# A change to a kernel

A Trainium2 kernel in raw Bass for eight cores. Each change is traced through the code before it is run; then its result is given, and at the end why.

## The inputs

From the reference program:

~~~python
kernel_name = 'mk_sandwich_d1_jaxref_2048_3e9a0f'
def setup_inputs(seed: int = 0):
    np.random.seed(seed)
    _w = jnp.asarray
    def _L0_attn_setup():
        import jax, jax.numpy as jnp
        import numpy as np
        B, T, D_MODEL = (4, 2048, 2048)
        NUM_HEADS, HEAD_SIZE = (16, 128)
        MODEL_SIZE = 2048
        key = jax.random.key(seed)
        ks = jax.random.split(key, 9)
        s = 0.02 / np.sqrt(D_MODEL)
        so = 0.02 / np.sqrt(NUM_HEADS * HEAD_SIZE)
        return {'query': jax.random.normal(ks[0], (B, T, D_MODEL), jnp.float32), 'w_q': jax.random.normal(ks[1], (D_MODEL, NUM_HEADS * HEAD_SIZE), jnp.float32) * s, 'b_q': jnp.zeros((NUM_HEADS * HEAD_SIZE,), jnp.float32), 'w_k': jax.random.normal(ks[2], (D_MODEL, NUM_HEADS * HEAD_SIZE), jnp.float32) * s, 'b_k': jnp.zeros((NUM_HEADS * HEAD_SIZE,), jnp.float32), 'w_v': jax.random.normal(ks[3], (D_MODEL, NUM_HEADS * HEAD_SIZE), jnp.float32) * s, 'b_v': jnp.zeros((NUM_HEADS * HEAD_SIZE,), jnp.float32), 'w_o': jax.random.normal(ks[4], (NUM_HEADS * HEAD_SIZE, MODEL_SIZE), jnp.float32) * so, 'b_o': jnp.zeros((MODEL_SIZE,), jnp.float32)}
    _L0_attn_in = _L0_attn_setup()
    def _L0_ffn_setup():
        import jax, jax.numpy as jnp
        import numpy as np
        ZERO_POINT = 128.0
        def _dequant(wq, scale):
            return (wq.astype(jnp.float32) - ZERO_POINT) * scale[:, None]
        key = jax.random.key(seed)
        ks = jax.random.split(key, 7)
        H, I = (2048, 8192)
        B, S = (2, 2048)
        hidden_state = jax.random.normal(ks[0], (B, S, H), dtype=jnp.float32)
        gate_w = jax.random.randint(ks[1], (I, H), 0, 256, dtype=jnp.int32)
        up_w = jax.random.randint(ks[2], (I, H), 0, 256, dtype=jnp.int32)
        down_w = jax.random.randint(ks[3], (H, I), 0, 256, dtype=jnp.int32)
        gate_scale = jax.random.uniform(ks[4], (I,), dtype=jnp.float32) * 0.02
        up_scale = jax.random.uniform(ks[5], (I,), dtype=jnp.float32) * 0.02
        down_scale = jax.random.uniform(ks[6], (H,), dtype=jnp.float32) * 0.02
        return {'hidden_state': hidden_state, 'gate_w': gate_w, 'gate_scale': gate_scale, 'up_w': up_w, 'up_scale': up_scale, 'down_w': down_w, 'down_scale': down_scale}
    _L0_ffn_in = _L0_ffn_setup()
    _d = {
        "L0_attn_query": _L0_attn_in["query"],
        "L0_attn_w_q": _L0_attn_in["w_q"],
        "L0_attn_b_q": _L0_attn_in["b_q"],
        "L0_attn_w_k": _L0_attn_in["w_k"],
        "L0_attn_b_k": _L0_attn_in["b_k"],
        "L0_attn_w_v": _L0_attn_in["w_v"],
        "L0_attn_b_v": _L0_attn_in["b_v"],
        "L0_attn_w_o": _L0_attn_in["w_o"],
        "L0_attn_b_o": _L0_attn_in["b_o"],
        "L0_ffn_gate_w": _L0_ffn_in["gate_w"],
        "L0_ffn_gate_scale": _L0_ffn_in["gate_scale"],
        "L0_ffn_up_w": _L0_ffn_in["up_w"],
        "L0_ffn_up_scale": _L0_ffn_in["up_scale"],
        "L0_ffn_down_w": _L0_ffn_in["down_w"],
        "L0_ffn_down_scale": _L0_ffn_in["down_scale"],
    }
    _x0 = _d["L0_attn_query"]
    _d["L0_attn_query"] = jax.random.normal(jax.random.fold_in(jax.random.key(seed), 1), (8, 4096, 2048), dtype=_x0.dtype)
    del _x0
    return _d
~~~

## The kernel

This version passes the check below. Parts that the changes do not touch are left out, as marked.

~~~python
import numpy as np
from contextlib import ExitStack
import concourse.bass as bass
import concourse.mybir as mybir
from concourse.bass_utils import run_bass_kernel_spmd
F32 = mybir.dt.float32
BF16 = mybir.dt.bfloat16
I32 = mybir.dt.int32
AF = mybir.ActivationFunctionType
ALU = mybir.AluOpType
AX = mybir.AxisListType
T = 4096
D = 2048
NH = 16
FF = 8192
NC = D // 128
NI = FF // 128
NG = T // 512
NT = T // 128
NS = NH * NG
EPS = 1e-5
QSCALE = float(1.0 / np.sqrt(128.0))
SHIFT = 35.0
NCONV = 384
NB = 8
LN_EXP = "natural_log_exp_and_others"
def units(s):
    return 2 * (s % NG) + 2 if 0 <= s < NS else 0
UBASE = [0]
# ... lines 30 to 108 stand in the diff
    bv_h = dram("bv", [128, NH], F32, "ExternalInput")
    bo_h = dram("bo", [D], F32, "ExternalInput")
    wgi_h = dram("wg", [NI, 128, NC, 128], I32, "ExternalInput")
    wui_h = dram("wu", [NI, 128, NC, 128], I32, "ExternalInput")
    wdi_h = dram("wd", [4, 16, 128, 4, 512], I32, "ExternalInput")
# ... lines 114 to 134 left out
    with ctx:
# ... lines 136 to 141 left out
        XT = region(131072)
        KV = region(20480)
        QB = region(3072)
        VB = region(2048)
        WB = region(16384)
        ST = region(12288)
        CV = region(4096)
# ... lines 149 to 153 left out
        OB = region(2048)
        SQ = region(2048)
        def sb(name, free, dt, at):
            return nc.alloc_sbuf_tensor_at(name, [128] + list(free), dt, offset=at)
        def small(name, n, dt=F32):
            size = n * (2 if dt == BF16 else 4)
            return sb(name, [n], dt, region((size + 31) // 32 * 32))
        xT = [sb(f"xT{g}", [NC, 512], BF16, XT + 16384 * g) for g in range(NG)]
        kb = [sb(f"k{i}", [512], BF16, KV + 1024 * i) for i in range(10)]
        vb = [sb(f"v{i}", [512], BF16, KV + 1024 * (19 - i)) for i in range(10)]
        qb = [sb(f"q{i}", [512], BF16, QB + 1024 * i) for i in range(3)]
# ... lines 165 to 170 left out
        hi_t = sb("lhi", [512], BF16, HL)
        lo_t = sb("llo", [512], BF16, HL + 1024)
        oraw = sb("oraw", [512], F32, OR)
        lr = sb("lr", [512], F32, LR)
# ... lines 175 to 181 stand in the diff
        og = [sb(f"og{i}", [NH, 512], BF16, XT + 65536 + 16384 * i) for i in range(2)]
        bo_t = sb("bo_t", [D], F32, XT + 98304)
        xr = [sb(f"xr{i}", [D], F32, XT + 98304 + 8192 * (1 + i)) for i in range(2)]
        osb = [sb("osb0", [D], F32, XT + 98304 + 24576), sb("osb1", [D], F32, KV)]
        x1t = [sb(f"x1t{i}", [D], F32, KV + 8192 * (1 + i)) for i in range(2)]
# ... lines 187 to 193 stand in the diff
        XB = [PB, KV + 32768]
        xb = [sb(f"xb{i}", [4, NC, 128], BF16, XB[i]) for i in range(2)]
        xs = [[sb(f"xs{i}{j}", [D], F32, XB[i] + 8192 * j) for j in range(2)]
# ... lines 197 to 204 left out
        ident = small("ident", 128, BF16)
        mask2 = small("mask2", 256, BF16)
        ones = small("ones", 128, BF16)
# ... lines 208 to 210 left out
        zero_t = small("zero_t", 1)
        bq_t = small("bq_t", NH)
        bk_t = small("bk_t", NH)
        bv_t = small("bv_t", NH)
# ... lines 215 to 221 stand in the diff
        mv = [sc[:, 2 * n:2 * n + 2] for n in range(4)]
# ... lines 223 to 229 stand in the diff
        ps_r = [E(nc.psum_tensor(f"ps_r{n}", [128, 512], F32)) for n in range(2)]
        bank = [ps_s[0][:, 0:512], ps_s[0][:, 512:1024],
                ps_s[1][:, 0:512], ps_s[1][:, 512:1024],
                ps_o[:], ps_m[:], ps_r[0][:], ps_r[1][:]]
        ps_mb = ps_m[:].bitcast(BF16)
        ps_rb = [ps_r[n][:].bitcast(BF16) for n in range(2)]
        def sem(name):
            return E(nc.semaphore(name))
        const = sem("const")
        io_rdy = sem("io_rdy")
        cst_ld = sem("cst_ld")
        pe_s, pe_pv, pe_it, pe_ms = sem("pe_s"), sem("pe_pv"), sem("pe_it"), sem("pe_ms")
        pe_w, pe_tr = sem("pe_w"), sem("pe_tr")
        pe_g, pe_u, pe_d = sem("pe_g"), sem("pe_u"), sem("pe_d")
        ac_exp, ac_ev, ac_or, ac_vt = sem("ac_exp"), sem("ac_ev"), sem("ac_or"), sem("ac_vt")
        ac_sl, ac_sq, ac_ln, ac_lr = sem("ac_sl"), sem("ac_sq"), sem("ac_ln"), sem("ac_lr")
        ac_rl, ac_rs, ac_xn, ac_cv = sem("ac_rl"), sem("ac_rs"), sem("ac_xn"), sem("ac_cv")
# ... lines 247 to 259 stand in the diff
        o_st = [sem(f"o_st{n}") for n in range(2)]
        wo_ld = sem("wo_ld")
        og_ld = [sem(f"og_ld{n}") for n in range(2)]
        bo_ld = sem("bo_ld")
        xr_ld = [sem(f"xr_ld{n}") for n in range(2)]
        x1_st = [sem(f"x1_st{n}") for n in range(2)]
        x2_st = [sem(f"x2_st{n}") for n in range(2)]
        wgu_ld = [sem(f"wgu_ld{n}") for n in range(6)]
        wd_ld = [sem(f"wd_ld{n}") for n in range(8)]
        ds_ld = sem("ds_ld")
        xb_ld = [sem(f"xb_ld{n}") for n in range(2)]
        xs_ld = [sem(f"xs_ld{n}") for n in range(4)]
        out_st = [sem(f"out_st{n}") for n in range(4)]
        block = E(nc.Block())
# ... lines 274 to 280 stand in the diff
            return 2 * ((b + tt // 2) % 2) + tt % 2
        XS_USE = {}
        for b_ in range(NB):
# ... lines 284 to 289 left out
        def _(t):
            def score(u, s, n):
                g = s % NG
# ... lines 293 to 299 stand in the diff
                def key(kt):
                    return kb[(k0 + kt // 4) % 10][:, kt % 4 * 128:kt % 4 * 128 + 128]
                if n < 2 * g:
                    for j in range(2):
                        ins = t.matmul(dst[:, 512 * j:512 * j + 512], lhsT=key(2 * n + j),
                                       rhs=q[:], start=True, stop=True)
                elif n == 2 * g:
# ... lines 307 to 310 left out
                    ins = t.matmul(dst[:, 640:1024], lhsT=key(4 * g + 1),
                                   rhs=q[:, 128:512], start=True, stop=True)
                else:
                    ins = t.matmul(dst[:, 0:256], lhsT=key(4 * g + 2), rhs=q[:, 256:512],
                                   start=True, stop=True)
                ins.then_inc(pe_s, 1)
            def pv(u, s, n):
                g = s % NG
                k0 = s - g
                if n < 2 * g:
                    t.wait_ge(ac_exp, u + 1)
# ... lines 322 to 330 left out
                if n < 2 * g:
                    for j in range(2):
                        ins = t.matmul(ps_o[:], lhsT=val(2 * n + j),
                                       rhs=p[:, 512 * j:512 * j + 512],
                                       start=(n == 0 and j == 0), stop=False)
                elif n == 2 * g:
# ... lines 337 to 340 left out
                    ins = t.matmul(ps_o[:, 128:512], lhsT=val(4 * g + 1),
                                   rhs=p[:, 640:1024], start=False, stop=False)
                else:
# ... lines 344 to 400 stand in the diff
                    ins.then_inc(pe_ms, 1)
                elif kind == "L":
                    misc_free(f)
                    t.wait_ge(dv_hl, f[1] + 1)
                    t.matmul(ps_m[:], lhsT=ones[:], rhs=hi_t[:], start=True, stop=False)
# ... lines 406 to 420 stand in the diff
                for n, sl in enumerate(SLOTS[s]):
                    attn = 0 <= s < NS
                    if attn:
                        u = UBASE[s] + n
# ... lines 425 to 462 left out
            for b in range(NB):
# ... lines 464 to 487 left out
                for c in range(4):
                    bk4 = bset(b + c + 1)
                    for icq in range(16):
                        di = (4 * b + c) * 16 + icq
                        t.wait_ge(wd_ld[di % 8], 16 * (di // 8 + 1))
                        for kk in range(4):
# ... lines 494 to 496 left out
                            for tt in range(4):
                                if ic == 0:
# ... lines 499 to 504 left out
                                    else:
                                        t.wait_ge(ac_tr, 2 * NT)
                                ins = t.matmul(bk4[tt],
# ... lines 508 to 510 left out
                        ins.then_inc(pe_d, 1)
        @block.scalar
        def _(a):
            def rstd(n, c, seen):
                a.wait_ge(dv_ag, seen)
                a.activation(out=rs_c[c], in_=mv[c][:, 1:2], func=AF.Ln, bias=eps_t[:],
                             scale=1.0).then_inc(ac_rl, 1)
                a.wait_ge(ac_rl, n)
                a.activation(out=rs_c[c], in_=rs_c[c], func=AF.Exp, bias=zero_t[:],
                             scale=-0.5).then_inc(ac_rs, 1)
            def ln_rstd(i):
                if i >= 2:
                    a.wait_ge(ac_xn, i - 1)
                rstd(i + 1, i % 2, i + 1)
# ... lines 525 to 534 stand in the diff
                a.wait_ge(pe_s, u + 1)
                if u >= 3:
                    a.wait_ge(pe_pv, u - 2)
                    a.wait_ge(dv_l, u - 2)
                if n == 0:
# ... lines 540 to 546 stand in the diff
                    a.wait_ge(dv_ob, s)
                a.copy(out=oraw[:], in_=ps_o[:]).then_inc(ac_or, 1)
            def filler(f):
                kind = f[0]
# ... lines 551 to 566 stand in the diff
                        j = ITEM[f[:2]]
                        a.wait_ge(pe_it, j + 1)
# ... lines 569 to 575 stand in the diff
                        elif kind == "K":
                            a.activation(out=kb[p % 10][:], in_=src, func=AF.Identity,
                                         bias=bk_t[:, h:h + 1], scale=1.0
                                         ).then_inc(ac_ev, 1)
                        else:
                            a.activation(out=vT[p % 2][:], in_=src, func=AF.Identity,
                                         bias=bv_t[:, h:h + 1], scale=1.0
                                         ).then_inc(ac_ev, 1)
                elif kind == "VT":
# ... lines 585 to 590 stand in the diff
                    a.wait_ge(ac_sl, q + 1)
                    a.activation(out=bb_c, in_=bb_c, func=AF.Exp, bias=zero_t[:],
                                 scale=0.5).then_inc(ac_sq, 1)
                elif kind == "L":
                    s = f[1]
                    a.wait_ge(pe_ms, MISC[f] + 1)
                    a.activation(out=lr[:], in_=ps_m[:], func=AF.Ln, bias=zero_t[:],
                                 scale=1.0).then_inc(ac_ln, 1)
                    a.wait_ge(ac_ln, s + 1)
                    a.activation(out=lr[:], in_=lr[:], func=AF.Exp, bias=zero_t[:],
                                 scale=-1.0).then_inc(ac_lr, 1)
                elif kind == "CV" and f[1] % 2 == 0:
# ... lines 603 to 606 left out
                    a.activation(out=cvt[0][:], in_=stg[k % 3][:], func=AF.Copy,
                                 bias=-128.0, scale=1.0).then_inc(ac_cv, 1)
# ... lines 609 to 673 left out
            for b in range(NB):
                bk4 = bset(b)
                for ic in range(NI):
# ... lines 677 to 680 left out
                    a.activation(out=sg[ic % 2][:], in_=bk4[2 * (ic % 2)], func=AF.Silu,
                                 bias=zero_t[:], scale=gs_t[:, ic:ic + 1]
# ... lines 683 to 690 left out
            block_rstd(NB - 1)
            for tt in range(4):
                block_norm(NB - 1, tt)
# ... lines 694 to 705 stand in the diff
            def nmr(n, c):
                v.wait_ge(ac_rs, n)
                v.scalar_tensor_tensor(out=nm_c[c], in0=mv[c][:, 0:1], scalar=-1.0,
                                       in1=rs_c[c], op0=ALU.mult, op1=ALU.mult
                                       ).then_inc(dv_nm, 1)
            def row_sum(u, s, n):
# ... lines 712 to 715 left out
                if n < 2 * g:
                    v.wait_ge(ac_exp, u + 1)
# ... lines 718 to 723 left out
                elif n == 2 * g:
# ... lines 725 to 738 left out
                    v.tensor_tensor(out=acc[:, 896:1024], in0=acc[:, 896:1024],
                                    in1=p[:, 512:640], op=ALU.add).then_inc(dv_l, 1)
                else:
                    v.wait_ge(dv_mk, 2 * s + 2)
                    v.wait_ge(dv_l, u)
                    v.tensor_tensor(out=acc[:, 256:512], in0=acc[:, 256:512],
                                    in1=p[:, 0:256], op=ALU.add).then_inc(dv_l, 1)
            def row_fold(s):
                v.wait_ge(dv_l, UBASE[s + 1])
                v.tensor_tensor(out=acc[:, 0:512], in0=acc[:, 0:512],
                                in1=acc[:, 512:1024], op=ALU.add).then_inc(dv_t, 1)
                v.wait_ge(dv_t, 3 * s + 2)
                if s >= 1:
                    v.wait_ge(pe_ms, MISC[("L", s - 1)] + 1)
# ... lines 753 to 756 left out
            def mask(u, s, n):
                p = pb[u % 3]
                v.wait_ge(ac_exp, u + 1)
                if n == 2 * (s % NG):
                    v.tensor_tensor(out=p[:, 512:768], in0=p[:, 512:768], in1=mask2[:],
                                    op=ALU.mult)
                v.tensor_tensor(out=p[:, 0:128], in0=p[:, 0:128], in1=mask2[:, 0:128],
# ... lines 764 to 770 stand in the diff
                v.wait_ge(ac_or, s + 1)
                if s >= 2:
# ... lines 773 to 779 stand in the diff
                    if half == 0:
# ... lines 781 to 838 stand in the diff
                    v.wait_ge(c_ld[k % 3], 16 * (k // 3 + 1))
                    if k >= 3:
                        v.wait_ge(c_st[1], 16 * (k // 2))
# ... lines 842 to 852 left out
            v.tensor_scalar(out=bq_t[:], in0=bq_t[:], scalar1=QSCALE, scalar2=None,
                            op0=ALU.mult, op1=ALU.bypass).then_inc(const, 1)
            ln_stats(0)
            nmr(1, 0)
            for s in STEPS:
                for n, sl in enumerate(SLOTS[s]):
                    if 0 <= s < NS:
                        u = UBASE[s] + n
                        row_sum(u, s, n)
                        if n + 1 < units(s):
                            if n + 1 >= 2 * (s % NG):
                                mask(u + 1, s, n + 1)
                        else:
                            if s + 1 < NS and (s + 1) % NG == 0:
# ... lines 867 to 873 stand in the diff
                w = 4 * i + n
                v.wait_ge(pe_w, w + 1)
                if n == 0 and i >= 1:
                    v.wait_ge(dv_ag, NT + 2 * i - 1)
# ... lines 878 to 880 left out
                v.tensor_tensor(out=part, in0=bank[n], in1=bo_t[:, 512 * n:512 * n + 512],
                                op=ALU.add).then_inc(dv_w, 1)
                v.wait_ge(dv_w, w + 1)
                ins = v.bn_stats(out=stats[2][:, 6 * n:6 * n + 6], in_=part)
                if n == 3:
                    ins.then_inc(dv_st, 1)
                    v.wait_ge(dv_st, NT + 2 * i + 1)
                    if i >= 1:
                        v.wait_ge(dv_nm, NT + 2 * i - 1)
# ... lines 890 to 953 left out
            for b in range(NB):
                bk4 = bset(b)
                for ic in range(NI):
# ... lines 957 to 959 left out
                    v.scalar_tensor_tensor(out=hT[:, ic, :], in0=bk4[2 * (ic % 2) + 1],
                                           scalar=us_t[:, ic:ic + 1], in1=sg[ic % 2][:],
                                           op0=ALU.mult, op1=ALU.mult).then_inc(dv_h, 1)
# ... lines 963 to 967 left out
                if b == 0:
                    v.wait_ge(ds_ld, 16)
                    for n in range(2):
                        v.wait_ge(x1_st[n], 16 * (NT // 2))
# ... lines 972 to 978 left out
        def _(g):
            def w_load(wi):
                g.dma_start(out=wb[wi % 4][:], in_=w_h[wi % 3][wi // 3]
# ... lines 982 to 1022 stand in the diff
            def xb_load(b):
                for n in range(2):
                    g.wait_ge(x2_st[n], 16 * (2 * b + 2))
# ... lines 1026 to 1028 left out
            def xs_load(b, tt):
                sl = xs_slot(b, tt)
                g.dma_start(out=xs[sl // 2][sl % 2][:], in_=x1_h[4 * b + tt]
                            ).then_inc(xs_ld[sl], 16)
            def out_store(b, tt):
                sl = xs_slot(b, tt)
                i = 4 * b + tt
                g.wait_ge(dv_xa, i + 1)
                g.dma_start(out=out_h[128 * i:128 * i + 128, :], in_=xs[sl // 2][sl % 2][:]
                            ).then_inc(out_st[sl], 16)
# ... lines 1039 to 1041 left out
            for n in range(2):
                g.wait_ge(c_st[n], 16 * (NCONV // 2))
            for n in range(2):
                g.wait_ge(x2_st[n], 16 * (NT // 2))
# ... lines 1046 to 1075 left out
        def _(q):
            for dst, src in ((bq_t, bq_h), (bk_t, bk_h), (bv_t, bv_h), (gs_t, gs_h),
                             (us_t, us_h)):
# ... lines 1079 to 1088 stand in the diff
                else:
                    q.wait_ge(dv_cv, k // 2 + 1)
            def c_load(k):
# ... lines 1092 to 1099 left out
            q.wait_ge(ac_xn, NT)
# ... lines 1101 to 1107 left out
            def xr_load(i):
                if i < 2:
                    q.wait_ge(pe_it, ITEM[("V", NS - 2 + i)] + 1)
# ... lines 1111 to 1121 left out
            def wgu_load(gi):
                k, m = gi // 2, gi % 2
                if gi >= 6:
                    q.wait_ge(pe_g if m == 0 else pe_u, k - 2)
                q.dma_start(out=wgu[gi % 6][:], in_=(wg_h if m == 0 else wu_h)[k % NI]
                            ).then_inc(wgu_ld[gi % 6], 16)
# ... lines 1128 to 1134 left out
            for i in range(NT):
                x1_store(i)
                if i + 2 < NT:
                    xr_load(i + 2)
                if i >= 2:
                    x2_store(i - 2)
# ... lines 1141 to 1160 stand in the diff
                    if di < 64 * NB:
                        wd_load(di)
    return nc
def _prep_inputs(
# ... lines 1165 to 1202 left out
~~~

## The check

Each version is built for the chip and then run in the instruction-level simulator with its race detector on. The run must end, and the outputs must be finite and agree with the reference within bounds. A version can fail by a data race, a semaphore race, a deadlock, NaN or inf, wrong values, a read of memory that it has not written, or a refusal by the build. The simulator fills memory that was never written with NaN and refuses most reads of bytes that still belong to an earlier tile.

## Change 1, to the kernel above

~~~diff
--- before.py
+++ after.py
@@ -30,79 +30,113 @@
 for _s in range(NS):
     UBASE.append(UBASE[-1] + units(_s))
 NU = UBASE[NS]
-def conv_items(s):
-    lo, hi = 6, 127
-    if s < lo or s > hi:
-        return range(0)
-    n = hi - lo + 1
-    return range((s - lo) * NCONV // n, (s - lo + 1) * NCONV // n)
-def fillers(s):
-    p = s + 2
+PACE = [(0, 2.3), (5, 3.32), (11, 4.35), (19, 5.35), (72, 10.3)]
+PACE_END = [(0, 2.3), (5, 3.32), (11, 4.35), (19, 5.35), (28, 6.3), (40, 7.3), (54, 8.3),
+            (72, 8.4)]
+def begun(h, t):
+    pace = PACE_END if h == NH - 1 else PACE
+    for (t0, f0), (t1, f1) in zip(pace, pace[1:]):
+        if t <= t1:
+            return NG * h + f0 + (f1 - f0) * (t - t0) / (t1 - t0)
+def filler_block(p):
     out = []
-    if 0 <= p < NG:
+    if p == 0:
         for i in range(4):
-            out += [("TR", 4 * p + i, 0), ("TR", 4 * p + i, 1)]
-    if p < NS:
-        for dc in range(NC):
-            if dc == 8 and s + 1 >= 0:
-                out.append(("VT", s + 1))
-            out.append(("Q", p, dc))
-        for dc in range(NC):
-            if dc == 4 and s - 1 >= 0:
-                out.append(("L", s - 1))
-            if dc == 10:
-                out.append(("NQ", p))
-            out.append(("K", p, dc))
-        for dc in range(NC):
-            if dc == 10:
-                out.append(("NK", p))
-            out.append(("V", p, dc))
-    else:
-        if s + 1 < NS:
-            out.append(("VT", s + 1))
-        out.append(("L", s - 1))
+            out += [("TR", i, 0), ("TR", i, 1)]
+    kqv = [(k, p, dc) for k in "KQV" for dc in range(NC)] if p < NS else [("", p, 0)]
+    for n, f in enumerate(kqv):
+        if p >= 1:
+            if n == 0:
+                out.append(("RQ", p - 1))
+            if n == 4 or p == NS:
+                out.append(("SR", p - 1))
+            if n == 6 or p == NS:
+                out.append(("VT", p - 1))
+            if n == 10 or p == NS:
+                out.append(("MH", p - 1))
+        if n == 20:
+            out.append(("SK", p))
+        if n == 28:
+            out.append(("NK", p))
+        if n == 32:
+            out.append(("RK", p))
+        if n == 36:
+            out.append(("SQ", p))
+        if n == 44:
+            out.append(("NQ", p))
+        if p < NS:
+            out.append(f)
+        if p < NG - 1 and n % 6 == 2:
+            i = 4 * (p + 1) + n // 12
+            out.append(("TR", i, n // 6 % 2))
     return out
-def slots(s):
-    n = max(units(s), 1)
-    out = [[] for _ in range(n)]
-    fl = fillers(s)
-    for k, f in enumerate(fl):
-        out[k * n // len(fl)].append(f)
-    cv = list(conv_items(s))
-    for k, c in enumerate(cv):
-        out[(2 * k + 1) * n // (2 * len(cv))].append(("CV", c))
+def deal():
+    line = []
+    for p in range(NS + 1):
+        blk = filler_block(p)
+        line += [(p + 0.25 * k / len(blk) if p == NS else p + k / len(blk), f)
+                 for k, f in enumerate(blk)]
+    out = {-1: [[]]}
+    early = set()
+    due = []
+    def put(sl, f):
+        if f in early:
+            return
+        if f in due:
+            due.remove(f)
+        elif due and f[0] in ("VT", "L", "NQ", "NK", "TR"):
+            early.add(due[0])
+            sl.append(due.pop())
+        sl.append(f)
+        if f[0] in ("NK", "NQ"):
+            due.append(("R" + f[0][1], f[1]))
+    at = 0
+    while line[at][0] < begun(0, 0):
+        put(out[-1][0], line[at][1])
+        at += 1
+    cv = 0
+    for s in range(NS):
+        h, g = s // NG, s % NG
+        n_slots = units(s)
+        out[s] = []
+        for n in range(n_slots):
+            sl = []
+            if n == 1 and s >= 1:
+                put(sl, ("L", s - 1))
+            goal = begun(h, g * g + g + n + 1)
+            while at < len(line) and line[at][0] < goal:
+                put(sl, line[at][1])
+                at += 1
+            if n == min(2, n_slots - 1) and s >= 1:
+                sl.append(("OB", s - 1))
+            u = UBASE[s] + n
+            while cv < NCONV and u >= 46 and cv * 1092 < (u - 46) * NCONV:
+                sl.append(("CV", cv))
+                cv += 1
+            out[s].append(sl)
+    out[NS] = [[("L", NS - 1), ("OB", NS - 1)]]
     return out
-STEPS = list(range(-2, NS + 1))
-SLOTS = {s: slots(s) for s in STEPS}
+SLOTS = deal()
+STEPS = list(range(-1, NS + 1))
+IN_ORDER = [f for s in STEPS for sl in SLOTS[s] for f in sl]
 ITEM = {}
-EV_ACT = {}
-EV_DVE = {}
-for _s in STEPS:
-    for _sl in SLOTS[_s]:
-        for _f in _sl:
-            if _f[0] == "TR":
-                ITEM[_f] = len(ITEM)
-                if _f[2] == 0:
-                    EV_ACT[_f] = len(EV_ACT) + 1
-                else:
-                    EV_DVE[_f] = len(EV_DVE) + 1
-            elif _f[0] in "QKV" and _f[-1] == NC - 1:
-                ITEM[_f[:2]] = len(ITEM)
-                EV_ACT[_f[:2]] = len(EV_ACT) + 1
-ITEM_AT = {j: f for f, j in ITEM.items()}
+for _f in IN_ORDER:
+    if _f[0] in "KQV" and _f[-1] == NC - 1:
+        ITEM[_f[:2]] = len(ITEM)
 MISC = {}
-for _s in STEPS:
-    for _sl in SLOTS[_s]:
-        for _f in _sl:
-            if _f[0] in ("VT", "L", "NQ", "NK"):
-                MISC[_f] = len(MISC)
+for _f in IN_ORDER:
+    if _f[0] in ("VT", "L", "NQ", "NK", "TR"):
+        MISC[_f] = len(MISC)
 MISC_AT = {j: f for f, j in MISC.items()}
+XBUF = [i % 3 if i < 27 else (i - 27) % 2 for i in range(NT)]
+XUSE = [XBUF[:i].count(XBUF[i]) for i in range(NT)]
+XPREV = [max([j for j in range(i) if XBUF[j] == XBUF[i]], default=None) for i in range(NT)]
 def build():
     nc = bass.Bass("TRN2", target_bir_lowering=False)
     def dram(name, shape, dt, kind):
         return nc.dram_tensor(name, shape, dt, kind=kind).ap()
     x_h = dram("x", [T, D], F32, "ExternalInput")
-    w_h = [dram(n, [NH, 128, NC, 128], F32, "ExternalInput") for n in ("wq", "wk", "wv")]
+    w_h = [dram(n, [NH, 128, NC, 128], F32, "ExternalInput") for n in ("wk", "wq", "wv")]
     wo_h = dram("wo", [NH, 128, D], F32, "ExternalInput")
     bq_h = dram("bq", [128, NH], F32, "ExternalInput")
     bk_h = dram("bk", [128, NH], F32, "ExternalInput")
@@ -175,7 +209,8 @@
         ob = [sb(f"ob{i}", [512], BF16, OB + 1024 * i) for i in range(2)]
         sqq = sb("sqq", [512], BF16, SQ)
         sqk = sb("sqk", [512], BF16, SQ + 1024)
-        xin = [sb(f"xin{i}", [D], F32, ST + 8192 * i) for i in range(2)]
+        xin = [sb(f"xin{i}", [D], F32, at) for i, at in
+               enumerate((ST, ST + 8192, XT + 16384 * 7 + 8192))]
         xn_a = [sb(f"xn{i}", [D], BF16, XT + 16384 * 7 + 4096 * i) for i in range(2)]
         xn_b = sb("xnb", [D], BF16, KV + 8 * 1024)
         wo_t = sb("wo_t", [NH, D], BF16, XT)
@@ -187,7 +222,9 @@
         xn2 = [sb(f"xn2{i}", [D], BF16, KV + 24576 + 4096 * i) for i in range(2)]
         x2t = [sb(f"x2t{i}", [D], BF16, KV + 32768 + 4096 * i) for i in range(2)]
         hT = sb("hT", [NI, 512], BF16, XT)
-        wgu = [sb(f"wgu{i}", [NC, 128], BF16, XT + 65536 + 4096 * i) for i in range(6)]
+        wgu = [sb(f"wgu{i}", [NC, 128], BF16,
+                  XT + 65536 + 4096 * i if i < 4 else KV + 50176 + 4096 * (i - 4))
+               for i in range(6)]
         ds_t = sb("ds_t", [D], F32, XT + 90112)
         wdp = [sb(f"wdp{i}", [4, 512], BF16, XT + 98304 + 4096 * i) for i in range(8)]
         dsb = [sb(f"dsb{i}", [D], F32, KV + 8192 * i) for i in range(4)]
@@ -215,7 +252,7 @@
         gs_t = small("gs_t", NI)
         us_t = small("us_t", NI)
         st_t = small("st", 96)
-        sc = small("sc", 24)
+        sc = small("sc", 25)
         def cell(n):
             return sc[:, n:n + 1]
         stats = [st_t[:, 24 * n:24 * n + 24] for n in range(4)]
@@ -223,7 +260,7 @@
         rs_c = [cell(8 + n) for n in range(4)]
         nm_c = [cell(12 + n) for n in range(4)]
         nq_c, nk_c, km_c, pr_c, bb_c = [cell(16 + n) for n in range(5)]
-        mh_c = [cell(21), cell(22)]
+        mh_c = [cell(21 + n) for n in range(4)]
         ps_s = [E(nc.psum_tensor(f"ps_s{n}", [128, 1024], F32)) for n in range(2)]
         ps_o = E(nc.psum_tensor("ps_o", [128, 512], F32))
         ps_m = E(nc.psum_tensor("ps_m", [128, 512], F32))
@@ -247,13 +284,14 @@
         ac_on, ac_x2, ac_tr = sem("ac_on"), sem("ac_x2"), sem("ac_tr")
         ac_sg, ac_r4, ac_ap = sem("ac_sg"), sem("ac_r4"), sem("ac_ap")
         dv_st, dv_ag, dv_nm, dv_ev = sem("dv_st"), sem("dv_ag"), sem("dv_nm"), sem("dv_ev")
+        ac_tx = sem("ac_tx")
         dv_l, dv_t, dv_mk, dv_hl = sem("dv_l"), sem("dv_t"), sem("dv_mk"), sem("dv_hl")
         dv_sq, dv_nq, dv_nk, dv_km = sem("dv_sq"), sem("dv_nq"), sem("dv_nk"), sem("dv_km")
         dv_pr, dv_mh, dv_ob, dv_cv = sem("dv_pr"), sem("dv_mh"), sem("dv_ob"), sem("dv_cv")
         dv_w, dv_x1 = sem("dv_w"), sem("dv_x1")
         dv_h, dv_d, dv_a4, dv_n4, dv_xa = (sem("dv_h"), sem("dv_d"), sem("dv_a4"),
                                            sem("dv_n4"), sem("dv_xa"))
-        x_ld = [sem(f"x_ld{n}") for n in range(2)]
+        x_ld = [sem(f"x_ld{n}") for n in range(3)]
         w_ld = [sem(f"w_ld{n}") for n in range(4)]
         c_ld = [sem(f"c_ld{n}") for n in range(3)]
         c_st = [sem(f"c_st{n}") for n in range(2)]
@@ -274,7 +312,7 @@
         def xn_of(t):
             return xn_a[t % 2] if t < 28 else xn_b
         def wi_of(kind, p):
-            return 3 * (p // NG) + "QKV".index(kind)
+            return 3 * (p // NG) + "KQV".index(kind)
         def xs_slot(b, tt):
             if b < NB - 1:
                 return 2 * (b % 2) + tt % 2
@@ -293,7 +331,7 @@
                 if u >= 2:
                     t.wait_ge(ac_exp, u - 1)
                 if n == 0:
-                    t.wait_ge(ac_ev, EV_ACT[("K", s)])
+                    t.wait_ge(ac_ev, ITEM[("Q", s)] + 1)
                 dst = ps_s[u % 2]
                 q = qb[s % 3]
                 k0 = s - g
@@ -344,57 +382,55 @@
                     ins = t.matmul(ps_o[:, 256:512], lhsT=val(4 * g + 2), rhs=p[:, 0:256],
                                    start=False, stop=True)
                 ins.then_inc(pe_pv, 1)
-            def ring_free(j):
-                if j >= 2:
-                    f = ITEM_AT[j - 2]
-                    if f in EV_ACT:
-                        t.wait_ge(ac_ev, EV_ACT[f])
-                    else:
-                        t.wait_ge(dv_ev, EV_DVE[f])
             def misc_free(f):
                 if MISC[f] == 0:
                     return
-                kind, e = MISC_AT[MISC[f] - 1]
+                was = MISC_AT[MISC[f] - 1]
+                kind, e = was[:2]
                 if kind == "VT":
                     t.wait_ge(ac_vt, e + 1)
                 elif kind == "L":
                     t.wait_ge(ac_ln, e + 1)
                 elif kind == "NQ":
                     t.wait_ge(dv_nq, e + 1)
+                elif kind == "NK":
+                    t.wait_ge(dv_nk, e + 1)
+                elif was[2] == 0:
+                    t.wait_ge(ac_tx, e + 1)
                 else:
-                    t.wait_ge(dv_nk, e + 1)
+                    t.wait_ge(dv_ev, e + 1)
             def filler(f):
                 kind = f[0]
-                if kind == "TR":
-                    _, i, half = f
-                    j = ITEM[f]
-                    t.wait_ge(ac_xn, i + 1)
-                    ring_free(j)
-                    for c in range(8):
-                        lo = (8 * half + c) * 128
-                        ins = t.transpose(ps_rb[j % 2][:, 128 * c:128 * c + 128],
-                                          xn_of(i)[:, lo:lo + 128], ident[:])
-                    ins.then_inc(pe_it, 1)
-                elif kind in "QKV":
+                if kind in "KQV":
                     _, p, dc = f
                     j = ITEM[f[:2]]
                     wi = wi_of(kind, p)
                     if dc == 0:
-                        ring_free(j)
+                        if j >= 2:
+                            t.wait_ge(ac_ev, j - 1)
                         if p % NG == 0:
                             t.wait_ge(w_ld[wi % 4], 16 * (wi // 4 + 1))
-                        if p < NG and kind == "Q":
-                            t.wait_ge(ac_ev, EV_ACT[("TR", 4 * p + 3, 0)])
-                            t.wait_ge(dv_ev, EV_DVE[("TR", 4 * p + 3, 1)])
+                        if p < NG and kind == "K":
+                            t.wait_ge(ac_tx, 4 * p + 4)
+                            t.wait_ge(dv_ev, 4 * p + 4)
                     ins = t.matmul(ps_r[j % 2][:], lhsT=wb[wi % 4][:, dc, :],
                                    rhs=xT[p % NG][:, dc, :],
                                    start=(dc == 0), stop=(dc == NC - 1))
                     if dc == NC - 1:
                         ins.then_inc(pe_it, 1)
+                elif kind == "TR":
+                    _, i, half = f
+                    t.wait_ge(ac_xn, i + 1)
+                    misc_free(f)
+                    for c in range(8):
+                        lo = (8 * half + c) * 128
+                        ins = t.transpose(ps_mb[:, 128 * c:128 * c + 128],
+                                          xn_of(i)[:, lo:lo + 128], ident[:])
+                    ins.then_inc(pe_ms, 1)
                 elif kind == "VT":
                     q = f[1]
                     misc_free(f)
-                    t.wait_ge(ac_ev, EV_ACT[("V", q)])
+                    t.wait_ge(ac_ev, ITEM[("V", q)] + 1)
                     for c in range(4):
                         ins = t.transpose(ps_mb[:, 128 * c:128 * c + 128],
                                           vT[q % 2][:, 128 * c:128 * c + 128], ident[:])
@@ -406,15 +442,15 @@
                     ins = t.matmul(ps_m[:], lhsT=ones[:], rhs=lo_t[:],
                                    start=False, stop=True)
                     ins.then_inc(pe_ms, 1)
+                elif kind == "NK":
+                    misc_free(f)
+                    t.wait_ge(dv_sq, 2 * f[1] + 1)
+                    ins = t.matmul(ps_m[:], lhsT=ones[:], rhs=sqk[:], start=True, stop=True)
+                    ins.then_inc(pe_ms, 1)
                 elif kind == "NQ":
                     misc_free(f)
-                    t.wait_ge(dv_sq, 2 * f[1] + 1)
+                    t.wait_ge(dv_sq, 2 * f[1] + 2)
                     ins = t.matmul(ps_m[:], lhsT=ones[:], rhs=sqq[:], start=True, stop=True)
-                    ins.then_inc(pe_ms, 1)
-                elif kind == "NK":
-                    misc_free(f)
-                    t.wait_ge(dv_sq, 2 * f[1] + 2)
-                    ins = t.matmul(ps_m[:], lhsT=ones[:], rhs=sqk[:], start=True, stop=True)
                     ins.then_inc(pe_ms, 1)
             t.wait_ge(const, 1)
             for s in STEPS:
@@ -525,10 +561,10 @@
             def ln_apply(i):
                 a.wait_ge(dv_nm, i + 1)
                 if 2 <= i < 28:
-                    a.wait_ge(pe_it, ITEM[("TR", i - 2, 1)] + 1)
+                    a.wait_ge(pe_ms, MISC[("TR", i - 2, 1)] + 1)
                 elif i > 28:
-                    a.wait_ge(pe_it, ITEM[("TR", i - 1, 1)] + 1)
-                a.activation(out=xn_of(i)[:], in_=xin[i % 2][:], func=AF.Identity,
+                    a.wait_ge(pe_ms, MISC[("TR", i - 1, 1)] + 1)
+                a.activation(out=xn_of(i)[:], in_=xin[XBUF[i]][:], func=AF.Identity,
                              bias=nm_c[i % 2], scale=rs_c[i % 2]).then_inc(ac_xn, 1)
             def exp(u, s, n):
                 g = s % NG
@@ -540,7 +576,7 @@
                     a.wait_ge(dv_mh, s + 1)
                 w = 256 if n == 2 * g + 1 else 1024
                 a.activation(out=pb[u % 3][:, 0:w], in_=ps_s[u % 2][:, 0:w], func=AF.Exp,
-                             bias=mh_c[s % 2], scale=1.0).then_inc(ac_exp, 1)
+                             bias=mh_c[s % 4], scale=1.0).then_inc(ac_exp, 1)
             def oraw_out(s):
                 a.wait_ge(pe_pv, UBASE[s + 1])
                 if s >= 1:
@@ -551,16 +587,15 @@
                 if kind == "TR":
                     _, i, half = f
                     if half == 0:
-                        j = ITEM[f]
                         p, lo = i // 4, i % 4 * 128
-                        a.wait_ge(pe_it, j + 1)
+                        a.wait_ge(pe_ms, MISC[f] + 1)
                         a.copy(out=xT[p][:, 0:8, lo:lo + 128],
-                               in_=ps_rb[j % 2].rearrange("p (c t) -> p c t", t=128)
-                               ).then_inc(ac_ev, 1)
+                               in_=ps_mb.rearrange("p (c t) -> p c t", t=128)
+                               ).then_inc(ac_tx, 1)
                     elif i + 1 < NT:
                         ln_rstd(i + 1)
                         ln_apply(i + 1)
-                elif kind in "QKV":
+                elif kind in "KQV":
                     if f[2] == NC - 1:
                         p = f[1]
                         h = p // NG
@@ -569,7 +604,7 @@
                         src = ps_r[j % 2][:]
                         if kind == "Q":
                             if p >= 3:
-                                a.wait_ge(dv_sq, 2 * (p - 3) + 1)
+                                a.wait_ge(dv_sq, 2 * (p - 3) + 2)
                             a.activation(out=qb[p % 3][:], in_=src, func=AF.Identity,
                                          bias=bq_t[:, h:h + 1], scale=QSCALE
                                          ).then_inc(ac_ev, 1)
@@ -585,6 +620,8 @@
                     q = f[1]
                     a.wait_ge(pe_ms, MISC[f] + 1)
                     a.copy(out=vb[q % 10][:], in_=ps_mb[:, 0:512]).then_inc(ac_vt, 1)
+                elif kind == "SR":
+                    q = f[1]
                     a.wait_ge(dv_pr, q + 1)
                     a.activation(out=bb_c, in_=pr_c, func=AF.Ln, bias=zero_t[:],
                                  scale=1.0).then_inc(ac_sl, 1)
@@ -694,12 +731,12 @@
         @block.vector
         def _(v):
             def ln_stats(i):
-                v.wait_ge(x_ld[i % 2], 16 * (i // 2 + 1))
+                v.wait_ge(x_ld[XBUF[i]], 16 * (XUSE[i] + 1))
                 if i >= 2:
                     v.wait_ge(dv_nm, i - 1)
                 for c in range(4):
                     ins = v.bn_stats(out=stats[i % 2][:, 6 * c:6 * c + 6],
-                                     in_=xin[i % 2][:, 512 * c:512 * c + 512])
+                                     in_=xin[XBUF[i]][:, 512 * c:512 * c + 512])
                 ins.then_inc(dv_st, 1)
                 v.wait_ge(dv_st, i + 1)
                 v.bn_aggr(out=mv[i % 2], in_=stats[i % 2]).then_inc(dv_ag, 1)
@@ -764,7 +801,7 @@
                                 op=ALU.mult).then_inc(dv_mk, 1)
             def bound(q):
                 v.wait_ge(ac_sq, q + 1)
-                v.tensor_scalar(out=mh_c[q % 2], in0=bb_c, scalar1=-1.01, scalar2=SHIFT,
+                v.tensor_scalar(out=mh_c[q % 4], in0=bb_c, scalar1=-1.01, scalar2=SHIFT,
                                 op0=ALU.mult, op1=ALU.add).then_inc(dv_mh, 1)
             def o_out(s):
                 v.wait_ge(ac_lr, s + 1)
@@ -773,7 +810,7 @@
                     v.wait_ge(o_st[s % 2], 16 * (s // 2))
                 v.tensor_tensor(out=ob[s % 2][:], in0=oraw[:], in1=lr[:], op=ALU.mult
                                 ).then_inc(dv_ob, 1)
-            def filler(f, s):
+            def filler(f):
                 kind = f[0]
                 if kind == "TR":
                     _, i, half = f
@@ -781,58 +818,54 @@
                         if i + 1 < NT:
                             ln_stats(i + 1)
                     else:
-                        j = ITEM[f]
                         p, lo = i // 4, i % 4 * 128
-                        v.wait_ge(pe_it, j + 1)
+                        v.wait_ge(pe_ms, MISC[f] + 1)
                         v.tensor_copy(out=xT[p][:, 8:16, lo:lo + 128],
-                                      in_=ps_rb[j % 2].rearrange("p (c t) -> p c t", t=128)
+                                      in_=ps_mb.rearrange("p (c t) -> p c t", t=128)
                                       ).then_inc(dv_ev, 1)
                         if i + 1 < NT:
                             nmr(i + 2, (i + 1) % 2)
-                elif kind == "K":
-                    _, p, dc = f
-                    if dc == 0 and p >= 1:
-                        bound(p - 1)
-                    elif dc == 4:
-                        v.wait_ge(ac_ev, EV_ACT[("Q", p)])
-                        if p >= 1:
-                            v.wait_ge(pe_ms, MISC[("NQ", p - 1)] + 1)
-                        v.tensor_tensor(out=sqq[:], in0=qb[p % 3][:], in1=qb[p % 3][:],
-                                        op=ALU.mult).then_inc(dv_sq, 1)
-                    elif dc == 12 and s >= 1:
-                        o_out(s - 1)
-                elif kind == "V":
-                    _, p, dc = f
-                    if dc == 0:
-                        v.wait_ge(pe_ms, MISC[("NQ", p)] + 1)
-                        if p >= 1:
-                            v.wait_ge(dv_pr, p)
-                        v.tensor_reduce(out=nq_c, in_=ps_m[:], axis=AX.X, op=ALU.max
-                                        ).then_inc(dv_nq, 1)
-                    elif dc == 4:
-                        v.wait_ge(ac_ev, EV_ACT[("K", p)])
-                        if p >= 1:
-                            v.wait_ge(pe_ms, MISC[("NK", p - 1)] + 1)
-                        v.tensor_tensor(out=sqk[:], in0=kb[p % 10][:], in1=kb[p % 10][:],
-                                        op=ALU.mult).then_inc(dv_sq, 1)
-                    elif dc == NC - 1:
-                        v.wait_ge(pe_ms, MISC[("NK", p)] + 1)
-                        v.tensor_reduce(out=nk_c, in_=ps_m[:], axis=AX.X, op=ALU.max
-                                        ).then_inc(dv_nk, 1)
-                        v.wait_ge(dv_nk, p + 1)
-                        if p % NG == 0:
-                            v.tensor_copy(out=km_c, in_=nk_c).then_inc(dv_km, 1)
-                        else:
-                            v.tensor_tensor(out=km_c, in0=km_c, in1=nk_c, op=ALU.max
-                                            ).then_inc(dv_km, 1)
-                        v.wait_ge(dv_km, p + 1)
-                        if p >= 1:
-                            v.wait_ge(ac_sl, p)
-                        v.tensor_scalar(out=pr_c, in0=nq_c, scalar1=km_c, scalar2=1e-18,
-                                        op0=ALU.mult, op1=ALU.max).then_inc(dv_pr, 1)
-                elif kind == "VT" and s + 2 >= NS:
+                elif kind == "SK":
+                    p = f[1]
+                    v.wait_ge(ac_ev, ITEM[("K", p)] + 1)
+                    if p >= 1:
+                        v.wait_ge(pe_ms, MISC[("NK", p - 1)] + 1)
+                    v.tensor_tensor(out=sqk[:], in0=kb[p % 10][:], in1=kb[p % 10][:],
+                                    op=ALU.mult).then_inc(dv_sq, 1)
+                elif kind == "SQ":
+                    p = f[1]
+                    v.wait_ge(ac_ev, ITEM[("Q", p)] + 1)
+                    if p >= 1:
+                        v.wait_ge(pe_ms, MISC[("NQ", p - 1)] + 1)
+                    v.tensor_tensor(out=sqq[:], in0=qb[p % 3][:], in1=qb[p % 3][:],
+                                    op=ALU.mult).then_inc(dv_sq, 1)
+                elif kind == "RK":
+                    p = f[1]
+                    v.wait_ge(pe_ms, MISC[("NK", p)] + 1)
+                    if p >= 1:
+                        v.wait_ge(dv_pr, p)
+                    v.tensor_reduce(out=nk_c, in_=ps_m[:], axis=AX.X, op=ALU.max
+                                    ).then_inc(dv_nk, 1)
+                    v.wait_ge(dv_nk, p + 1)
+                    if p % NG == 0:
+                        v.tensor_copy(out=km_c, in_=nk_c).then_inc(dv_km, 1)
+                    else:
+                        v.tensor_tensor(out=km_c, in0=km_c, in1=nk_c, op=ALU.max
+                                        ).then_inc(dv_km, 1)
+                elif kind == "RQ":
+                    p = f[1]
+                    v.wait_ge(pe_ms, MISC[("NQ", p)] + 1)
+                    v.tensor_reduce(out=nq_c, in_=ps_m[:], axis=AX.X, op=ALU.max
+                                    ).then_inc(dv_nq, 1)
+                    v.wait_ge(dv_nq, p + 1)
+                    v.wait_ge(dv_km, p + 1)
+                    if p >= 1:
+                        v.wait_ge(ac_sl, p)
+                    v.tensor_scalar(out=pr_c, in0=nq_c, scalar1=km_c, scalar2=1e-18,
+                                    op0=ALU.mult, op1=ALU.max).then_inc(dv_pr, 1)
+                elif kind == "MH":
                     bound(f[1])
-                elif kind == "L" and s + 2 >= NS:
+                elif kind == "OB":
                     o_out(f[1])
                 elif kind == "CV" and f[1] % 2 == 1:
                     k = f[1]
@@ -867,7 +900,7 @@
                                 mask(u + 1, s + 1, 0)
                             row_fold(s)
                     for f in sl:
-                        filler(f, s)
+                        filler(f)
                 if s == -1:
                     mask(0, 0, 0)
             def o_evac(i, n):
@@ -982,41 +1015,49 @@
                             ).then_inc(w_ld[wi % 4], 16)
             def og_load(gi):
                 s = NS - NG + gi
+                if gi < 2:
+                    g.wait_ge(pe_it, ITEM[("V", NS - 4 + gi)] + 1)
                 g.wait_ge(o_st[s % 2], 16 * (s // 2 + 1))
                 g.dma_start(out=og[gi % 2][:],
                             in_=o_h.rearrange("h p t -> p h t")[:, :, 512 * gi:512 * gi + 512]
                             ).then_inc(og_ld[gi % 2], 16)
+            def dead_group(p):
+                j = p - (NS - NG)
+                if j != 4 and j != 5 and j != 7:
+                    g.wait_ge(pe_it, ITEM[("V", p)] + 1)
+                if j < 4:
+                    g.dma_start(out=wo_t[:, 4 * j:4 * j + 4, :],
+                                in_=wo_h.rearrange("h p n -> p h n")[:, 4 * j:4 * j + 4, :]
+                                ).then_inc(wo_ld, 16)
+                elif j == 6:
+                    g.dma_start(out=bo_t[:], in_=bo_h.partition_broadcast(128)
+                                ).then_inc(bo_ld, 16)
             g.iota(ioj[:], pattern=[[1, 128]], base=0, channel_multiplier=0)
             g.iota(ioi[:], pattern=[[0, 128]], base=0, channel_multiplier=1
                    ).then_inc(io_rdy, 1)
             for wi in range(4):
+                if wi >= 1:
+                    g.wait_ge(ac_xn, (0, 2, 4, 8)[wi])
                 w_load(wi)
             for s in STEPS:
-                p = s + 2
                 for sl in SLOTS[s]:
                     for f in sl:
-                        if f[0] in "QKV" and f[2] == NC - 1 and p % NG == NG - 1:
-                            wi = wi_of(f[0], p) + 4
+                        if f[0] in "KQV" and f[2] == NC - 1 and f[1] % NG == NG - 1:
+                            wi = wi_of(f[0], f[1]) + 4
                             if wi < 3 * NH:
                                 g.wait_ge(pe_it, ITEM[f[:2]] + 1)
                                 w_load(wi)
-                        if f[0] == "L":
+                        if f[0] == "V" and f[2] == NC - 1 and f[1] >= NS - NG:
+                            dead_group(f[1])
+                        if f[0] == "OB":
                             e = f[1]
                             g.wait_ge(dv_ob, e + 1)
                             g.dma_start(out=o_h[e // NG][:, e % NG * 512:e % NG * 512 + 512],
                                         in_=ob[e % 2][:]).then_inc(o_st[e % 2], 16)
-                if NS - NG <= p < NS:
-                    j = p - (NS - NG)
-                    g.wait_ge(pe_it, ITEM[("V", p)] + 1)
-                    if j < 4:
-                        g.dma_start(out=wo_t[:, 4 * j:4 * j + 4, :],
-                                    in_=wo_h.rearrange("h p n -> p h n")[:, 4 * j:4 * j + 4, :]
-                                    ).then_inc(wo_ld, 16)
-                    elif j < 6:
-                        og_load(j - 4)
-                    elif j == 6:
-                        g.dma_start(out=bo_t[:], in_=bo_h.partition_broadcast(128)
-                                    ).then_inc(bo_ld, 16)
+                if s == NS - NG + 1:
+                    og_load(0)
+                elif s == NS - NG + 2:
+                    og_load(1)
             for gi in range(2, NG):
                 g.wait_ge(pe_w, 16 * (gi - 1))
                 og_load(gi)
@@ -1079,10 +1120,10 @@
                 q.dma_start(out=dst[:], in_=src).then_inc(cst_ld, 16)
             q.wait_ge(const, 1)
             for i in range(NT):
-                if i >= 2:
-                    q.wait_ge(ac_xn, i - 1)
-                q.dma_start(out=xin[i % 2][:], in_=x_h[128 * i:128 * i + 128, :]
-                            ).then_inc(x_ld[i % 2], 16)
+                if XPREV[i] is not None:
+                    q.wait_ge(ac_xn, XPREV[i] + 1)
+                q.dma_start(out=xin[XBUF[i]][:], in_=x_h[128 * i:128 * i + 128, :]
+                            ).then_inc(x_ld[XBUF[i]], 16)
             def converted(k):
                 if k % 2 == 0:
                     q.wait_ge(ac_cv, k // 2 + 1)
@@ -1141,20 +1182,23 @@
                 if i == 28:
                     for n in range(2):
                         q.wait_ge(c_st[n], 16 * (NCONV // 2))
-                    for gi in range(4):
+                    q.wait_ge(pe_w, 112)
+                    for gi in range(6):
                         wgu_load(gi)
             q.wait_ge(pe_w, 4 * NT)
-            for gi in range(4, 6):
-                wgu_load(gi)
             q.dma_start(out=ds_t[:], in_=ds_h.partition_broadcast(128)).then_inc(ds_ld, 16)
+            wgu_load(6)
+            wgu_load(7)
             x2_store(30)
+            wgu_load(8)
+            wgu_load(9)
             x2_store(31)
             for di in range(8):
                 wd_load(di)
             for b in range(NB):
                 for j in range(2 * NI):
                     gi = 2 * NI * b + j + 6
-                    if gi < 2 * NI * NB:
+                    if 10 <= gi < 2 * NI * NB:
                         wgu_load(gi)
                 for j in range(64):
                     di = 64 * b + j + 8
~~~

### Trace

1. Hunks in order.
- Tables: `conv_items`, `fillers`, `slots` become `filler_block`, `begun`, `deal`. `STEPS` starts at -1. Order per group is K, Q, V; `RQ`, `RK`, `SK`, `SQ`, `SR`, `MH`, `OB` become fillers. `XBUF`, `XUSE`, `XPREV` appear.
- SBUF: third `xin` at XT+122880; `wgu[4..5]` at KV+50176; `sc` 25 cells; four `mh_c`.
- Semaphores: `ac_tx` and a third `x_ld`.
- PE: `TR` moves from `ps_r` to `ps_m`; waits use `ITEM`/`MISC`.
- ACT: `TR` copy increments `ac_tx`; `SR` split from `VT`.
- DVE: bound chain and `o_out` become own fillers.
- Pool: `dead_group`, `og_load` waits, early `w_load` waits, `OB` store.
- SP: x ring, `wgu` load order around `x2_store(30)`, `x2_store(31)`.

2. Kind tests. `f[0] in "KQV"` is a substring test. `"RQ"`, `"SK"`, `"CV"`, `"OB"`, `"MH"` are not substrings, and `("", p, 0)` is never appended because of `if p < NS`. Correct.

3. Does the pace deliver each group in time? Units before step g of a head number g²+g, and `goal` uses g²+g+n+1, at most 72, so `begun` never falls off the table. `MH(s)` sits in block s+1 at 15/65 = 0.231 (blocks 1 to 6) or 13/57 = 0.228 (blocks 7 to 127). `exp(s, 0)` waits `dv_mh, s + 1`. If the score and exp run one slot ahead, the required time is g²+g-1: g=1, 2.50 against 2.23; g=2 (t=5), 3.32 against 3.23; g=3 (t=11), 4.35; g=4 (t=19), 5.35; g=5 (t=29), 6.28; g=6, 7.40; g=7, 8.71. Each suffices. The last head at t=28 already has 6.3. At t=72, 128.4 passes the last element at 128.19, so `MH(127)` is dealt. The exact slot loops of PE and ACT are left out; the knots fit one slot of lookahead.

4. Does it run too far ahead? `K(8h+10)` overwrites `kb[8h%10]`. Its final K matmul is index 19 of 57, at 10.333; the head ends at 10.3, so the evacuation follows the head's scores in PE order through `pe_it`. `Q(s+3)` evacuates at s+3.65, against maxima 2.71 (g=0) and 10.3 (g=7), so `qb` is free. `VT(8h+10)` is in block 8h+11, after the head. `MH` reaches q=s+2, and four `mh_c` leave q-4=s-2. All hold.

5. The `ps_m` chain. `misc_free` waits on the previous user's consumer: `ac_vt`, `ac_ln`, `dv_nq`, `dv_nk`, `ac_tx` or `dv_ev`. `ac_tx` and `dv_ev` rise once per i in order, so e+1 is right. Could `RQ` lie after the next `ps_m` user and block PE? `put` appends `due.pop()` before any such user and skips the later copy through `early`. `L(127)` bypasses `put`, but `RQ(127)` was dealt before it. A transpose half is 1024 bf16 = 2048 bytes, one bank.

6. `ps_r` ring. Only K, Q, V use it; item j waits `ac_ev, j - 1`, the evacuation of j-2. `ac_ev` now rises once per item, in `ITEM` order. `score` waits Q's count, which includes K's.

7. Bound chain. `SK` gives `dv_sq` 2p+1 and `SQ` 2p+2; NK, NQ and Q's reuse wait match. `RQ` rewrites `nq_c`, read by the previous product: `RK(p)` earlier on that queue waits `dv_pr, p`. `km_c` has the same wait. `pr_c` is guarded by `ac_sl, p`. `bb_c` is rewritten by `SR(q+1)` after `dv_pr` q+2, which follows `MH(q)` on DVE. Closed.

8. First-head LayerNorm. TRs of block p fall at n=2,8,...,44: four i, two halves, before `K(p+1)`, which waits `ac_tx` and `dv_ev` 4p+4. `XBUF[26]`=2 is the last use of `xin[2]`; 27 maps to 0 (previous 24), 28 to 1 (previous 25). `xin[2]` covers the upper half of `xT[7]`, first written by the DVE copy of `TR(28,1)`, whose PE producer waited `ac_xn` 29, past both readers of tile 26. `xn_a` in the lower half is last read by `TR(27,1)`, before `TR(28,0)` on PE. `xn_b` covers `kb`/`vb` 8 and 9; `TR(31,1)` is in block 6, before `K(8)`.

9. Conversions start at unit 47. `q.wait_ge(ac_xn, NT)` stands after the x loads, and the last TR (about 6.9) precedes t=42 (7.5), so no cycle forms. Item 383: 418236 < 424320, so all 384 are dealt.

10. Output tail. `L(s-1)` is at slot 1, `OB(s-1)` after it in slot 1 or 2. Is `lr` overwritten while `o_out(s-2)` reads? With three or more slots, `row_fold(s-1)` follows that read and PE waits `dv_hl`. After a two-slot step the guard is `oraw_out(s-1)`'s `dv_ob` wait; its call place is left out.

11. Pool. `og_load(0)` after step 121 waits V(124), reached near t=16 in step 123; until then DVE needs only stores 119 and 120, already issued. `og_load(1)` after step 122 waits V(125), in step 124; `o_out(123)` needs store 121, issued in step 122. No cycle. The `wo_t` quarter j is exactly `xT[j]`, and V(120+j) is awaited; og and `bo_t` wait V(124), V(125), V(126). Early `w_load` thresholds 2, 4, 8 need no later weight: the TRs of the first four tiles already bring `ac_xn` to 5, past the 4 that V(0)'s weights need.

12. `wgu`. The printed region order puts KV+50176 at ST+8192, so tiles 4 and 5 cover the third staging tile and CV. Both `c_st` totals are awaited before loading. Tiles 0 to 3 cover `og[0]`, whose last use is i=27: `pe_w` 112. `ds_t` waits 128.

13. Can `wgu_load(6)` hang, waiting `pe_g` 1 before `x2_store(30)`? Gate 0 needs `xb` of block 0, and `xb_load(0)` waits only x2 count 32 per semaphore, tiles 0 to 3. Stores through 29 are issued, so tiles 30 and 31 can be produced. Pool also waits all of x2 at a later printed line; whether `xb_load(0)` is issued before it (three lines left out there) decides this. Its per-block threshold would be idle otherwise, which fits the early place. `wgu_load(8)` and `(9)` need only gate and up 1. The loop starts at 10, so nothing repeats.

14. Space grows from 96 to 128 bytes for `sc`; semaphores by two. No certain fault appears. The riskiest access is the overlay of `xin[2]` on `xT[7]`, closed by PE's `t.wait_ge(ac_xn, i + 1)`; the remaining risk is a hang around `wgu_load(6)` or slot order in left-out lines. The forecast is a pass.

Verdict before the run: it passes the check (chance of passing: 77 in 100).

### Result

The version passed the check. It also gave the right result on a Trainium2 chip.

## Why change 1 passed

A near version deadlocked:

~~~text
DeadlockException: Deadlock detected!
simulate(): machine quiescent with 5 timeline(s) still parked — deadlock:
  Core 0: DVE waits for PE, PE waits for DVE.
  Core 0: DVE is stuck at I-57408 (EventSemaphore, just before kernel.py:809): pe_ms (Sem106) is 17 and must be >= 18. PE I-383 (Matmult, kernel.py:413) would add 1, but comes 8 instructions after I-375, where PE is stuck; 558 more instructions would add to it.
  Core 0: PE is stuck at I-375 (EventSemaphore, just before kernel.py:413): dv_nq (Sem140) is 0 and must be >= 1. DVE I-57413 (TensorReduce, kernel.py:844) would add 1, but comes 5 instructions after I-57408, where DVE is stuck; 127 more instructions would add to it.
[cut]
~~~

From that version to this one:

~~~diff
--- before.py
+++ after.py
@@ -32,5 +32,6 @@
 NU = UBASE[NS]
 PACE = [(0, 2.3), (5, 3.32), (11, 4.35), (19, 5.35), (72, 10.3)]
-PACE_END = [(0, 2.3), (5, 3.32), (11, 4.35), (19, 5.35), (54, 8.3), (72, 8.4)]
+PACE_END = [(0, 2.3), (5, 3.32), (11, 4.35), (19, 5.35), (28, 6.3), (40, 7.3), (54, 8.3),
+            (72, 8.4)]
 def begun(h, t):
     pace = PACE_END if h == NH - 1 else PACE
@@ -77,7 +78,20 @@
                  for k, f in enumerate(blk)]
     out = {-1: [[]]}
+    early = set()
+    due = []
+    def put(sl, f):
+        if f in early:
+            return
+        if f in due:
+            due.remove(f)
+        elif due and f[0] in ("VT", "L", "NQ", "NK", "TR"):
+            early.add(due[0])
+            sl.append(due.pop())
+        sl.append(f)
+        if f[0] in ("NK", "NQ"):
+            due.append(("R" + f[0][1], f[1]))
     at = 0
     while line[at][0] < begun(0, 0):
-        out[-1][0].append(line[at][1])
+        put(out[-1][0], line[at][1])
         at += 1
     cv = 0
@@ -89,8 +103,8 @@
             sl = []
             if n == 1 and s >= 1:
-                sl.append(("L", s - 1))
+                put(sl, ("L", s - 1))
             goal = begun(h, g * g + g + n + 1)
             while at < len(line) and line[at][0] < goal:
-                sl.append(line[at][1])
+                put(sl, line[at][1])
                 at += 1
             if n == min(2, n_slots - 1) and s >= 1:
@@ -1174,5 +1188,9 @@
             q.wait_ge(pe_w, 4 * NT)
             q.dma_start(out=ds_t[:], in_=ds_h.partition_broadcast(128)).then_inc(ds_ld, 16)
+            wgu_load(6)
+            wgu_load(7)
             x2_store(30)
+            wgu_load(8)
+            wgu_load(9)
             x2_store(31)
             for di in range(8):
@@ -1181,5 +1199,5 @@
                 for j in range(2 * NI):
                     gi = 2 * NI * b + j + 6
-                    if gi < 2 * NI * NB:
+                    if 10 <= gi < 2 * NI * NB:
                         wgu_load(gi)
                 for j in range(64):
~~~

The easiest place to break was the single bank `ps_m`, now shared by transposes, `VT`, `L`, `NQ` and `NK`. On PE, `misc_free` makes each user wait for the consumer of the one before it. For `NQ` that is `t.wait_ge(dv_nq, e + 1)`, which only DVE's `RQ` filler raises. If the list places another `ps_m` user before `RQ`, and DVE's own share of that user comes first, DVE waits for PE and PE for DVE.

The message shows this. PE is stuck on `dv_nq` 0 of 1 just before a Matmult; DVE is stuck on `pe_ms` 17 of 18, while its TensorReduce, which would raise `dv_nq`, comes 5 instructions later. This is a `TR` filler between `NQ` and `RQ`: in block 0, `NQ` stands at n=44 as the 17th user of the bank, a `TR` is added at n=44 as the 18th, and `RQ` waits for block 1.

In the passing version `put` holds the rule: after `NK` or `NQ` it records the reduction in `due`, and `elif due and f[0] in ("VT", "L", "NQ", "NK", "TR")` appends it before the next user of the bank. The near version called plain `append` and had no such move. PE and DVE walk the same `SLOTS`, so the reduction precedes the next user on DVE too. The rule comes from the code; the message confirms it.

The trace in hindsight. The forecast was right. Step 5 decided it: it asked whether `RQ` could lie after the next `ps_m` user and closed that with `put`, the lines the near version lacks.

Step 2 holds: an empty kind would match `in "KQV"`, but the guard `if p < NS` keeps it out of the list. Step 8 has one false index: `K(p+1)` waits for `ac_tx` and `dv_ev` 4p+8, not 4p+4, which is the count of `K(p)`; its conclusion stands, since the transposes of block p end with tile 4p+7.

Step 3's requirement list recounts: g=1 2.504, g=5 about 6.28, g=7 about 8.71, and 15/65 and 13/57 hold.

Steps 3 and 10 rested on left-out slot loops, and step 13 on the unseen place of `xb_load(0)`. The pass settles those doubts as to a hang; the chip run gave the right result as well.

To carry over. When several producers take turns in one PSUM bank and each waits for the previous consumer, check in the merged instruction list that every consumer comes before the next user of that bank on the consuming engine, above all when a generated schedule interleaves new users such as transposes.
